# A change to a kernel

A Trainium2 kernel in raw Bass. Each change is traced through the code before it is run; then its result is given, and at the end why.

## The inputs

From the reference program:

~~~python
kernel_name = 'mk_early_fusion_d1_tok_img2048_r4_1f2298'
~~~

The reference program's inputs, by name, type and shape:

~~~text
x: float32 [8, 256, 64, 2]
txt: float32 [8, 128, 512]
L0_tok_log_dt: float32 [256]
L0_tok_log_w_real: float32 [256, 64]
L0_tok_w_imag: float32 [256, 64]
L0_attn_W_to_kv: float32 [128, 512]
L0_attn_W_compress: float32 [64, 128]
L0_attn_ln_gamma: float32 [64]
L0_attn_ln_beta: float32 [64]
L0_attn_W_q_comp: float32 [64, 64]
L0_attn_W_kv_comp: float32 [128, 64]
L0_attn_W_comp2lat: float32 [128, 64]
L0_attn_W_out_res: float32 [512, 128]
L0_attn_b_out_res: float32 [512]
L0_ffn_gate_weight: float32 [8, 512]
L0_ffn_gate_w: float32 [8, 352, 512]
L0_ffn_up_w: float32 [8, 352, 512]
L0_ffn_down_w: float32 [8, 512, 352]
L0_ffn_sh_gate_w: float32 [704, 512]
L0_ffn_sh_up_w: float32 [704, 512]
L0_ffn_sh_down_w: float32 [512, 704]
~~~

## The kernel

This version passes the check below. Parts that the changes do not touch are left out, as marked.

~~~python
from contextlib import ExitStack
import concourse.bass as bass
import numpy as np
from concourse import mybir
F32 = mybir.dt.float32
I32 = mybir.dt.int32
U32 = mybir.dt.uint32
F16 = mybir.dt.float16
ALU = mybir.AluOpType
ACT = mybir.ActivationFunctionType
AX = mybir.AxisListType
P = 128
B, H, N, D = 8, 256, 64, 512
TXT = 128
S = H + TXT
TB = S // P
NT = B * TB
ROWS = B * S
DC = 64
E, EG = 8, 4
F = 352
KC = D // P
FCH = [0, P, F - P]
BLK = 2 * KC * F + len(FCH) * D
NSH = 2
NB = NSH + E
SLOT_TILES = (2 * ROWS + E * (P - 1)) // P
# ... lines 28 to 32 left out
SCALE = DC**-0.5
# ... lines 34 to 38 left out
X_SCALE = 2.0**11
W_SCALE = 2.0**8
# ... lines 41 to 46 left out
GCH, UCH = 6, 5
# ... lines 48 to 53 left out
GATE_UNITS, UP_UNITS, HALF_M = (0, 2, 4, 5, 7, 9), (1, 3, 4, 6, 8, 10), 2
# ... lines 55 to 59 left out
class Steps:
    def __init__(self, sem, names, looped=False):
        self.sem, self.names, self.looped, self.done = sem, list(names), looped, 0
        assert len(set(self.names)) == len(self.names)
    def at(self, name, i=0):
        n = self.names.index(name) + 1
        if not self.looped:
            return n
        return (i + 1) * len(self.names) + n
    def last(self, i=0):
# ... lines 70 to 76 left out
def columns(items):
    cols, at = {}, 0
    for name, width in items:
        cols[name] = (at, at + width)
        at += width
    return cols, at
# ... lines 83 to 89 stand in the diff
    ("k_rot", P), ("v", P), ("gamma", 1), ("beta", 1), ("bias", D),
])
SIN_PI = 3.1415925
LIM = 0.5 - 2e-7
C1 = 6.28125
C2 = round((TWO_PI - C1) * 2**21) / 2**21
# ... lines 96 to 103 left out
def early_table():
    real = (np.arange(P) < HALF)[:, None]
    return fill(EARLY, NEARLY, {"phase": np.where(real, 0.0, -0.25), "half_pi": np.pi / 2, "half_pi_low": SIN_PI / 2})
def rope_table():
    dim = np.arange(0, DC, 2, dtype=np.float32) / np.float32(DC)
    inv = np.float32(1.0) / np.power(np.float32(10000.0), dim, dtype=np.float32)
    ang = (np.arange(S, dtype=np.float32)[:, None] * inv[None, :]).astype(np.float64)
    cos, sin = np.cos(ang).T, np.sin(ang).T
    p = np.arange(P)[:, None]
    return fill(ROPE, NROPE, {
        "cos": np.concatenate([cos] * 4), "sin": np.concatenate([-sin, sin, -sin, sin]),
        "mask": np.where(np.arange(P)[None, :] > p, NEG, 0.0),
    })
def late_table():
    p = np.arange(P)[:, None]
# ... lines 119 to 130 stand in the diff
        def sb(name, shape, dt=F32):
            return ctx.enter_context(nc.sbuf_tensor(name, shape, dt))
        def sem(name):
            return ctx.enter_context(nc.semaphore(name))
        def steps(name, names, looped=False):
            return Steps(sem(name), names, looped)
# ... lines 137 to 140 left out
        gate_T = sb("gate_T", [P, KC * E])
        PS = ctx.enter_context(nc.psum_tensor("PS", [P, 8, 512], F32))
# ... lines 143 to 151 left out
        def lc(name):
            return late[:, LATE[name][0]:LATE[name][1]]
        ident = lc("ident")
        XT1_AT = NB * BLK - 3 * D
        HT0 = XT1_AT - NT * D
        htok = cut(big, HT0, NT, D)
# ... lines 158 to 167 left out
        MAG_B, CR, CI = cut(big, 0, Q), cut(big, 3 * Q, Q), cut(big, R2 + 9 * Q, Q)
        MAG_ZW = PS.rearrange("p b x -> p (b x)")
# ... lines 170 to 214 left out
        BASE, RHOB = cut(work, 12 * H, 3 * H), cut(work, 16 * H, 3 * H)
        DT, EW, WI, S_, KS, TH, SH, CH, RZ, RW, RHO, R, X1, X2 = (
            SA[0], SA[1], SA[2], SA[3], SA[4], SA[5], SA[6], SA[7], BASE[:, 0:H], BASE[:, H:2 * H], RHOB[:, 2 * H:3 * H], BASE[:, 2 * H:3 * H], SA[8], SA[9])
# ... lines 218 to 241 left out
        def tok_scalar(act):
            act.wait_ge(set_v.sem, set_v.at("xf2"))
            act.activation(XTH, XF, ACT.Tanh, scale=0.5).then_inc(set_a.now("xt"), 1)
            act.wait_ge(set_v.sem, set_v.at("rho"))
            act.activation(TH, RHO, ACT.Tanh, scale=0.5).then_inc(set_a.now("th"), 1)
            act.wait_ge(set_v.sem, set_v.at("rho64"))
            for j in range(AW):
                last = act.activation(by_8(MAG_ZW)[:, :, j], RHOB[:, 0:2 * H], ACT.Exp, scale=float(j))
            last.then_inc(set_a.now("mag_zw"), 1)
            act.wait_ge(set_v.sem, set_v.at("r2"))
            act.wait_ge(s_early, 16)
            act.activation(SH, R, ACT.Sin, scale=SIN_PI).then_inc(set_a.now("sh"), 1)
            act.activation(CH, R, ACT.Sin, scale=SIN_PI, bias=ec("half_pi_low")).then_inc(set_a.now("ch"), 1)
            act.wait_ge(set_v.sem, set_v.at("fw"))
            for g in GROUPS:
                for j in range(AW):
                    out = by_8(TURN[:, g * Q:(g + 1) * Q])[:, :, j]
                    if g == 2:
                        last = act.activation(out, R, ACT.Identity, scale=float(j), bias=ec("phase"))
                    else:
                        last = act.activation(out, (RZ, RW)[g], ACT.Copy, scale=float(j))
                last.then_inc(set_a.now(f"t{g}"), 1)
            for g in GROUPS:
                part = slice(g * Q, (g + 1) * Q)
                act.wait_ge(set_v.sem, set_v.at(f"gt{g}"))
                act.activation(SIN[:, part], KT[:, part], ACT.Sin, scale=(2 if g == 2 else -2) * SIN_PI).then_inc(set_a.now(f"sin{g}"), 1)
                act.activation(TURN[:, part], KT[:, part], ACT.Abs).then_inc(set_a.now(f"abs{g}"), 1)
                act.wait_ge(set_a.sem, set_a.at(f"abs{g}"))
                act.activation(COS[:, part], TURN[:, part], ACT.Sin, scale=-2 * SIN_PI, bias=ec("half_pi")).then_inc(set_a.now(f"cos{g}"), 1)
            for j in range(AW):
                last = act.activation(by_8(MAG_B)[:, :, j], RHO, ACT.Exp, scale=float(j))
            last.then_inc(set_a.now("mag_b"), 1)
            act.wait_ge(s_par, 16)
            act.wait_ge(set_g.sem, set_g.at("wsum"))
            for x, part, mean in (("kv", pc("to_kv"), ec("centre_kv")), ("c", pc("compress_T"), ec("centre_c"))):
                act.activation(part, part, ACT.Copy, accum_out=mean).then_inc(wb_a.now(x + "_sum"), 1)
                act.wait_ge(wb_a.sem, wb_a.at(x + "_sum"))
                act.activation(mean, mean, ACT.Copy, scale=-1.0 / (D if x == "kv" else DC)).then_inc(wb_a.now(x + "_mean"), 1)
# ... lines 280 to 353 left out
        def tok_vector(dve):
            v = nc.vector
            def own():
                dve.wait_ge(set_v.sem, set_v.last())
# ... lines 358 to 376 left out
            v.tensor_scalar(XTH.bitcast(I32), XK, 127.0, 2.0**23, ALU.add, ALU.mult).then_inc(set_v.now("xbits"), 1)
# ... lines 378 to 422 left out
            v.tensor_tensor(X2, TH, X2, ALU.subtract).then_inc(set_v.now("t2"), 1)
            own()
            v.tensor_tensor(X2, X2, X1, ALU.subtract).then_inc(set_v.now("er"), 1)
            v.scalar_tensor_tensor(X3, SH, 2.0, CH, ALU.mult, ALU.mult).then_inc(set_v.now("t3"), 1)
# ... lines 427 to 429 left out
            v.tensor_tensor(X1, X3, WI, ALU.mult).then_inc(set_v.now("p1"), 1)
# ... lines 431 to 515 left out
        def turn_y(pe, k):
# ... lines 517 to 519 left out
            for x in range(4):
                mm = pe.transpose(PS[:, 4 + k % 4, x * P:(x + 1) * P], Y[:, 4 * k + x, :], ident)
# ... lines 522 to 533 left out
        CN = alloc(PAIRS, 3, 2 * DC)
        KROT, TQ, TK, VS, OT = alloc(S), alloc(S), alloc(S), alloc(3, P), alloc(S)
        CSQ = alloc(2 * 6, DC)
        WO = alloc(D)
# ... lines 538 to 542 left out
        XS = [cut(big, (3 + k) * D, D).bitcast(F16) for k in range(3)]
        P_AT = [0, P, 3 * P]
        T_AT = [0, 3 * P, 5 * P]
        WEIGHTS16 = big[:].bitcast(F16)
# ... lines 547 to 550 left out
            return cut(work, at, *dims)
        ST, MV, RS, VT, CVAR, CRS = small(NT, 6), small(NT, 2), small(NT), small(NT), small(NT), small(NT)
        NMAX, NMS, SUM, RSUM = small(2, 3), small(2, 3), small(2, 3), small(2, 3)
        NORM, NB_MAX, KSC, OSC = small(MCH), small(6), small(1), small(1)
        LOG = small(NT, E)
        R3 = lambda: small(NT, E)
# ... lines 557 to 562 stand in the diff
        NTILE, TINCL, BASE = small(E), small(E), small(E)
        SL, SLT, PAY = small(2, NT), small(2, NT), small(2 * NT, 2)
        IDX = SLT.bitcast(U32)
        ident16 = small(P // 2).bitcast(F16)
        EXPT, EOFF = small(SLOT_TILES), small(SLOT_TILES).bitcast(I32)
        SLOTS = small(SLOT_TILES, 2)
        G_NUM = [small(2).bitcast(U32) for _ in range(4)]
        S_NUM = [small(2).bitcast(U32) for _ in range(2)]
        GATE16 = small(KC * E).bitcast(F16)
# ... lines 572 to 577 left out
        AC = [small(F).bitcast(F16) for _ in range(2)]
        XT = [small(D) for _ in range(2)]
        SG = [small(F) for _ in range(2)]
        AT = [small(3 * P).bitcast(F16) for _ in range(2)]
        YO = [small(D) for _ in range(2)]
        assert st_at[0] <= WORK
        EXPC = cut(work, sc_at, SLOT_TILES, E)
# ... lines 585 to 587 left out
        X16, XT16 = [x.bitcast(F16) for x in X], [x.bitcast(F16) for x in XT]
        def x_turned(tile, at):
            return tile[:, at:at + 3 * D].bitcast(F16).rearrange("p (t k x) -> p t k x", t=3, k=2 * KC)
# ... lines 591 to 594 left out
        A_HIGH, A_LOW = (cut(work, ro_at + 3 * D + k * GCH * S // 2, GCH * S // 2).bitcast(F16).rearrange("p (m x) -> p m x", m=GCH) for k in range(2))
# ... lines 596 to 605 left out
        x2_d, slots_d, out_d = a["x2"], a["slots"], a["out"]
        s_zero, s_padz, s_pad, s_gate16, s_id16 = (sem(n) for n in ("s_zero", "s_padz", "s_pad", "s_gate16", "s_id16"))
# ... lines 608 to 635 left out
        lg_x, lg_high, lg_low, lg_logit, lg_read = (sem(f"lg_{n}") for n in ("x", "high", "low", "logit", "read"))
        ff_p, ff_silu, ff_mul, ff_hi, ff_lo, ff_add = (sem(f"ff_{n}") for n in ("p", "silu", "mul", "hi", "lo", "add"))
# ... lines 638 to 661 left out
        def out_weights(pe):
            pe.wait_ge(set_g.sem, set_g.at("wsum"))
            pe.wait_ge(tr_a.sem, tr_a.at(f"bank{2 * B - 1}"))
            pe.matmul(PS[:, 7, :], pc("lat_2"), pc("out_res_T"), start=True, stop=True).then_inc(cm_p.now("wo"), 1)
# ... lines 666 to 668 left out
        def copy_compressed(act, p):
            act.wait_ge(cm_p.sem, cm_p.at(f"c{p}"))
            for half in range(2):
                bank = PS[:, C_BANK[p] + half, 0:3 * DC]
                act.activation(CN[:, p, half, :], bank[:, 0:2 * DC], ACT.Copy)
                last = act.activation(CN[:, p, 2, half * DC:(half + 1) * DC], bank[:, 2 * DC:3 * DC], ACT.Copy)
            last.then_inc(cm_a.now(f"cn{p}"), 1)
# ... lines 676 to 683 left out
        def own_ln():
            nc.vector.wait_ge(ln_v.sem, ln_v.last())
# ... lines 686 to 701 left out
        def cn_groups(p0, p1):
            return CN[:, p0:p1].rearrange("p q k (b d) -> p (q k b) d", d=DC)
        def squares(dve, g, p0, p1):
            v, at = nc.vector, slice(p0 * 6, p1 * 6)
            cn, sq = cn_groups(p0, p1), CSQ[:, 0:6 * (p1 - p0), :]
            dve.wait_ge(cm_a.sem, cm_a.at(f"cn{p1 - 1}"))
# ... lines 708 to 711 left out
            for p in range(p0, p1):
# ... lines 713 to 715 left out
        def scale_c(dve, g, p0, p1):
            at = slice(p0 * 6, p1 * 6)
            dve.wait_ge(ln_g.sem, ln_g.at(f"crs_{g}"))
            cn = cn_groups(p0, p1)
            nc.vector.tensor_tensor(cn, cn, CRS[:, at].unsqueeze(2).broadcast_to([P, (p1 - p0) * 6, DC]), ALU.mult).then_inc(
# ... lines 721 to 733 left out
        def c_scale(pool, g, p0, p1):
            at = slice(p0 * 6, p1 * 6)
            pool.wait_ge(ln_v.sem, ln_v.at(f"vc{p1 - 1}"))
            pool.tensor_tensor(CRS[:, at], CVAR[:, at], lc("minus_half")[:, at], ALU.pow).then_inc(ln_g.now(f"crs_{g}"), 1)
# ... lines 738 to 741 left out
        def gpsimd_prologue(pool):
            pool.wait_ge(tr_p.sem, tr_p.at("bank0"))
            pool.wait_ge(s_late, 16)
            pool.tensor_copy(ident16, ident).then_inc(s_id16, 1)
            pool.wait_ge(s_gate, 16)
            high, low = GATE16[:, 0:KC * E], GATE16[:, KC * E:2 * KC * E]
            pool.tensor_tensor(gate_T[:], gate_T[:], lc("w_scale").broadcast_to([P, KC * E]), ALU.mult).then_inc(s_gate16, 1)
            pool.wait_ge(s_gate16, 1)
            pool.tensor_copy(high, gate_T[:]).then_inc(s_gate16, 1)
            pool.wait_ge(s_gate16, 2)
# ... lines 752 to 763 stand in the diff
        LAST_FROM = LATE_PIECES.index((0, 0))
        SPLITS = SHARED_PIECES + len(LATE_PIECES)
        LATE_COUNT = [0] * (B * SH_UNITS)
        for n in range(43, B * SH_UNITS):
            u = UNITS[n][1]
            if n < 86:
                count_here = 0 if u in UP_UNITS else 2 if u >= MCH else 1
                LATE_COUNT[n] = min(count_here, LATE_PIECES.index((8, 0)) - PIECES - sum(LATE_COUNT))
            elif n < 94:
# ... lines 773 to 780 left out
        FIRST_OF = {block: SHARED_PIECES + LATE_PIECES.index((block, 0)) for block in (0, 1, 4, 5, 6, 7, 8)}
        def piece_of(q):
            return LATE_PIECES[q - SHARED_PIECES]
        def expert_of(block):
            return block if block < SHARED_BLOCK else block - NSH
        def piece_in(q):
            if q < SHARED_PIECES:
                return a["shared"][:, q * SP_COLS:(q + 1) * SP_COLS]
            block, k = piece_of(q)
            return a["weights"][expert_of(block)][:, k * PIECE:(k + 1) * PIECE]
        def piece_out(q, part):
# ... lines 792 to 794 left out
            block, k = piece_of(q)
            at = (2 * block + part) * BLK + k * PIECE
# ... lines 797 to 806 left out
        PLACES = [place(q) for q in range(SPLITS)]
        AHEAD = tuple(range(5, SHARED_PIECES)) + tuple(range(SHARED_PIECES + 4, SPLITS))
        def ahead(q):
            last = max((k for k in range(q) if PLACES[k] == PLACES[q]), default=q - 5)
# ... lines 811 to 833 left out
        def split(act, q):
# ... lines 835 to 857 left out
            act.activation(piece_out(q, 0), stage(q), ACT.Copy, scale=W_SCALE).then_inc(sp_high, 1)
        def split_low(dve, q):
# ... lines 860 to 862 left out
            nc.vector.scalar_tensor_tensor(piece_out(q, 1), stage(q), W_SCALE, piece_out(q, 0), ALU.mult, ALU.subtract).then_inc(sp_low, 1)
        def norms(pe):
            pe.wait_ge(nm_square, MCH)
            pe.wait_ge(wb_a.sem, wb_a.at("wb"))
            pe.matmul(PS[:, 7, 0:MCH], lc("ones"), NORM, start=True, stop=True).then_inc(nb_p, 1)
        def bound(dve):
            v = nc.vector
            def own():
                dve.wait_ge(nb_v.sem, nb_v.last())
            m = lambda k: NB_MAX[:, k:k + 1]
            dve.wait_ge(nb_p, 1)
            gate = PS[:, 7, 0:GATE_UNITS[-1] + 1]
            v.tensor_reduce(m(0), gate, AX.X, ALU.max).then_inc(nb_v.now("gmax"), 1)
# ... lines 876 to 881 left out
        def bound_scales(dve):
            v, m = nc.vector, lambda k: NB_MAX[:, k:k + 1]
            dve.wait_ge(nb_g.sem, nb_g.at("root"))
            v.tensor_scalar(KSC, m(5), TOP / D / (X_SCALE * W_SCALE), None, ALU.mult).then_inc(nb_v.now("ksc"), 1)
            v.scalar_tensor_tensor(OSC, m(4), D / TOP / W_SCALE, m(5), ALU.mult, ALU.mult).then_inc(nb_v.now("osc"), 1)
        def bound_root(pool):
            pool.wait_ge(nb_v.sem, nb_v.at("t_min"))
            pool.tensor_tensor(NB_MAX[:, 5:6], NB_MAX[:, 4:5], lc("minus_half")[:, 0:1], ALU.pow).then_inc(nb_g.now("root"), 1)
        def moments(dve, i, h):
# ... lines 891 to 897 left out
            dve.wait_ge(xm_v.sem, xm_v.last())
            v.tensor_scalar(RS[:, at], MV[:, at, 1], LN_EPS, X_SCALE**-2, ALU.add, ALU.mult).then_inc(did("m_eps"), 1)
        def deviation(pool, i, h):
            t0 = i * 6 + 3 * "ab".index(h)
            pool.wait_ge(xm_v.sem, xm_v.at(f"m_eps{i}{h}"))
            pool.tensor_tensor(RS[:, t0:t0 + 3], RS[:, t0:t0 + 3], lc("minus_half")[:, 0:3], ALU.pow).then_inc(xm_g.now(f"rs{i}{h}"), 1)
# ... lines 904 to 949 left out
        def ffn_tensor(pe, n0, n1):
            for n in range(n0, n1):
# ... lines 952 to 958 left out
                if u < MCH:
                    for c in range(KC):
                        at = 2 * SHARED0 + (u * KC + c) * P
                        high, low = (WEIGHTS16[:, at + part * NSH * BLK:at + part * NSH * BLK + P] for part in range(2))
# ... lines 963 to 979 left out
        def ffn_scalar(act, n0, n1):
            for n in range(n0, n1):
                b, u = UNITS[n]
                if u in GATE_UNITS:
# ... lines 984 to 992 left out
                    act.activation(SG_SH[g % 2][rows_of(m), :], PS[0:P // 2 if m == HALF_M else P, bank_of(n), 0:S], ACT.Silu,
                                   scale=1 / (X_SCALE * W_SCALE)).then_inc(ff_silu, 1)
# ... lines 995 to 1027 left out
        def read_logits(dve, k):
            dve.wait_ge(lg_logit, k + 1)
            b = LOGIT_ORDER[k]
            nc.vector.tensor_copy(LOG[:, 3 * b:3 * b + 3, :].rearrange("p t e -> p (t e)"), PS[:, 7, 0:3 * E]).then_inc(lg_read, 1)
# ... lines 1032 to 1070 left out
        def turn_probs(pe, i, bt):
            pe.wait_ge(at_a.sem, at_a.at(f"exp{bt}0_{i}"))
# ... lines 1073 to 1092 left out
        def out_tensor(pe, i):
            if i == 0:
                pe.wait_ge(cm_a.sem, cm_a.at("wo"))
            pe.wait_ge(at_a.sem, at_a.at(f"oT{i}"))
            for w in W6:
# ... lines 1098 to 1101 left out
                pe.matmul(PS[:, w % 3, :], OT[half, tb * P:(tb + 1) * P], WO[half, :], start=True, stop=True).then_inc(
# ... lines 1103 to 1106 left out
        def attn_tensor(pe):
# ... lines 1108 to 1128 left out
            pe.wait_ge(cm_a.sem, cm_a.at("wo"))
# ... lines 1130 to 1188 left out
        def own_at(dve):
            dve.wait_ge(at_v.sem, at_v.last())
# ... lines 1191 to 1433 left out
        def attn_gpsimd(pool):
# ... lines 1435 to 1455 left out
            pool.wait_ge(s_scat, 16 * 2 * NT)
            pool.dma_start(SLOTS.rearrange("p t c -> p (t c)").bitcast(U32), slots_d.rearrange("(p t) c -> p (t c)", p=P)).then_inc(
                s_slots, 16)
        def slot_writes(pool, n0, n1):
            for n in range(n0, n1):
                if n == 0:
                    pool.wait_ge(s_slots0, 16)
                    pool.wait_ge(ro_v.sem, ro_v.at("w1"))
# ... lines 1464 to 1466 left out
        def q_scalar(act, i):
            act.wait_ge(at_p.sem, at_p.at(f"ct{i}"))
            act.activation(CH_T, PS[:, 3, 0:S], ACT.Identity, scale=pc("gamma"), bias=pc("beta")).then_inc(at_a.now(f"chT{i}"), 1)
# ... lines 1470 to 1472 left out
        def exp_scalar(act, i):
            for bt in range(2):
                act.wait_ge(at_v.sem, at_v.at(f"nms{bt}_{i}"))
                for tb in (1, 2, 0):
                    act.activation(PR[bt][:, P_AT[tb]:P_AT[tb] + (tb + 1) * P], score(bt, tb), ACT.Exp,
                                   scale=SCALE, bias=NMS[:, bt, tb:tb + 1], accum_out=SUM[:, bt, tb:tb + 1]).then_inc(
                        at_a.now(f"exp{bt}{tb}_{i}"), 1)
# ... lines 1480 to 1499 left out
        def attn_scalar(act):
# ... lines 1501 to 1511 left out
                copy_turned(act, k)
            splits(act, 5, 6)
            copy_turned(act, 13)
            exp_scalar(act, 0)
            copy_turned(act, 15)
# ... lines 1517 to 1523 stand in the diff
            out_scalar(act, 0)
            splits(act, 7, 9)
            q_scalar(act, 1)
            rows_high(act, 0)
            splits(act, 9, 10)
# ... lines 1529 to 1603 left out
            act.wait_ge(ro_v.sem, ro_v.at("lsub"))
            act.activation(SC, SC, ACT.Exp, scale=1 / (X_SCALE * W_SCALE)).then_inc(ro_a.now("exp"), 1)
            ffn_splits(act, 63, B * SH_UNITS)
        def attn_sync(sp):
            def load(b, x, s):
                for t in range(3):
                    r = 3 * b + t
                    sp.wait_ge(s_x2[r % 3], 16 * (r // 3 + 1))
                    sp.dma_start_transpose(x[:, t], x2_d[r * P:(r + 1) * P, :]).then_inc(s, 16)
            def store_rows(b):
                for t in range(3 * b, 3 * b + 3):
                    sp.wait_ge(lg_low, t + 1)
                    sp.dma_start(x2_d[t * P:(t + 1) * P, :], XS[t % 3]).then_inc(s_x2[t % 3], 16)
            def store(b):
                for t in range(3):
                    sp.wait_ge(ff_add, 3 * b + t + 1)
                    sp.dma_start(out_d[(3 * b + t) * P:(3 * b + t + 1) * P, :], htile(b // 2, b % 2 * 3 + t)).then_inc(s_out[b], 16)
# ... lines 1621 to 1656 left out
            for t in range(4, SLOT_TILES):
                turn_rows(sp, t)
        def turn_rows(sp, t):
# ... lines 1660 to 1666 left out
                sp.wait_ge(ff_p, B * SH_UNITS)
            if t >= 4:
                sp.wait_ge(routed.up, t - 3)
            sp.dma_start_transpose(XT16[u].rearrange("p (k x) -> p k x", k=2 * KC), X16[u]).then_inc(s_xr[u], 16)
        ro_v = steps("ro_v", [
            "lmax", "lsub", "sum", "rsum", "score", "gs"]
# ... lines 1673 to 1679 stand in the diff
            nc.vector.wait_ge(ro_v.sem, ro_v.last())
        def did(name):
            return ro_v.now(name)
        def over(x, n):
            return x.unsqueeze(2).broadcast_to([P, NT, n])
        s_second = SEL[:, :, 0:EG]
        def route_logits():
# ... lines 1687 to 1689 left out
            nc.vector.tensor_tensor(SC, LOG, over(TMAX, E), ALU.subtract).then_inc(did("lsub"), 1)
        def pick(key, values, n, rank, best, sel, tmp):
# ... lines 1692 to 1694 left out
            nc.vector.tensor_tensor(tmp, values, over(best, n), ALU.is_equal).then_inc(did("eq_" + key), 1)
            own()
            nc.vector.tensor_tensor(tmp, tmp, lc(rank).unsqueeze(1).broadcast_to([P, NT, n]), ALU.mult).then_inc(did("rk_" + key), 1)
# ... lines 1698 to 1700 left out
            nc.vector.tensor_tensor(sel, tmp, over(TMAX, n), ALU.is_equal).then_inc(did("sel_" + key), 1)
            own()
            nc.vector.scalar_tensor_tensor(values, sel, -2.0, values, ALU.mult, ALU.add).then_inc(did("out_" + key), 1)
        def route_scores():
            nc.vector.wait_ge(ro_a.sem, ro_a.at("exp"))
# ... lines 1706 to 1710 left out
            nc.vector.tensor_tensor(SC, SC, over(M1, E), ALU.mult).then_inc(did("score"), 1)
            own()
            nc.vector.tensor_reduce(GS, SC.rearrange("p t (g e) -> p (t g) e", g=EG), AX.X, ALU.max).then_inc(did("gs"), 1)
        def route_groups_1():
            pick("g", GS, EG, "rank_g", M0, GSEL, GT)
        def route_groups_2():
            pick("h", GS, EG, "rank_g", M0, s_second, GT)
# ... lines 1718 to 1720 left out
            nc.vector.tensor_tensor(MS.rearrange("p t (g e) -> p (t g) e", g=EG), SC.rearrange("p t (g e) -> p (t g) e", g=EG),
                            GSEL.rearrange("p t g -> p (t g)").unsqueeze(2).broadcast_to([P, NT * EG, E // EG]),
                            ALU.mult).then_inc(did("ms"), 1)
        def route_experts_1():
            pick("0", MS, E, "rank_e", M0, SEL0, TMP)
        def route_experts_2():
            pick("1", MS, E, "rank_e", M1, SEL1, TMP)
            own()
            nc.vector.tensor_tensor(SEL, SEL0, SEL1, ALU.add).then_inc(did("sel"), 1)
        def route_counts():
            nc.vector.wait_ge(ro_p.sem, ro_p.at("count"))
            own()
            nc.vector.tensor_copy(TOT, PS[:, 7, NT * E:2 * NT * E].rearrange("p (t e) -> p e t", e=E)).then_inc(did("tot"), 1)
            nc.vector.tensor_copy(MS.rearrange("p t e -> p (t e)"), PS[:, 7, 0:NT * E]).then_inc(did("before"), 1)
            own()
            flat = lambda x: x.rearrange("p e t -> p (e t)")
            nc.vector.tensor_tensor_scan(flat(INCL), lc("scan"), flat(TOT), 0.0, ALU.mult, ALU.add).then_inc(did("incl"), 1)
            own()
            nc.vector.tensor_scalar(NTILE, INCL[:, :, NT - 1], 1.0 / P, 0.5 - 1.0 / (2 * P), ALU.mult, ALU.add).then_inc(did("nt"), 1)
# ... lines 1740 to 1744 left out
            nc.vector.tensor_tensor_scan(TINCL, lc("one_e"), NTILE, 0.0, ALU.mult, ALU.add).then_inc(did("tincl"), 1)
# ... lines 1746 to 1749 left out
        def route_slots():
# ... lines 1751 to 1753 left out
            nc.vector.tensor_tensor(INCL, INCL, BASE.unsqueeze(2).broadcast_to([P, E, NT]), ALU.add).then_inc(did("exclb"), 1)
            own()
            nc.vector.tensor_tensor(SC, MS, INCL.rearrange("p e t -> p t e"),
                            ALU.add).then_inc(did("slot"), 1)
# ... lines 1758 to 1762 left out
        def route_table():
# ... lines 1764 to 1766 left out
            nc.vector.tensor_scalar(SLT, SLT, MAGIC, None, ALU.add).then_inc(did("t2"), 1)
            own()
            nc.vector.tensor_scalar(SLT, SLT, MAGIC, None, ALU.subtract).then_inc(did("t3"), 1)
            own()
            nc.vector.tensor_scalar(SL, SL, float(SLOT_TILES), None, ALU.mult).then_inc(did("i56"), 1)
            own()
            nc.vector.scalar_tensor_tensor(IDX, SLT, 1.0 - P * SLOT_TILES, SL, ALU.mult, ALU.add).then_inc(did("idx"), 1)
            for k in range(2):
                nc.vector.tensor_copy(PAY[:, k * NT:(k + 1) * NT, 0].bitcast(U32), lc("token")).then_inc(did(f"tok{k}"), 1)
            for k, m in enumerate((M0, M1)):
                own()
                nc.vector.tensor_copy(PAY[:, k * NT:(k + 1) * NT, 1], m).then_inc(did(f"w{k}"), 1)
        def route_offsets():
            own()
            nc.vector.tensor_tensor(EXPC[0:1], lc("slot_tile")[0:1].unsqueeze(2).broadcast_to([1, SLOT_TILES, E]),
                            TINCL[0:1].unsqueeze(1).broadcast_to([1, SLOT_TILES, E]), ALU.is_ge).then_inc(did("cmp"), 1)
            own()
            nc.vector.tensor_reduce(EXPT[0:1], EXPC[0:1], AX.X, ALU.add).then_inc(did("exp"), 1)
# ... lines 1785 to 1791 stand in the diff
            nc.vector.tensor_tensor(EXPT[0:1], EXPT[0:1], past, ALU.add).then_inc(did("block"), 1)
            own()
            nc.vector.tensor_tensor(EXPT[0:1], EXPT[0:1], last, ALU.add).then_inc(did("block7"), 1)
            own()
            nc.vector.tensor_scalar(EOFF[0:1], EXPT[0:1], float(2 * BLK), None, ALU.mult).then_inc(did("eoff"), 1)
        def count(pe):
            pe.wait_ge(ro_v.sem, ro_v.at("sel"))
            sel = SEL.rearrange("p t e -> p (t e)")
            pe.matmul(PS[:, 7, 0:NT * E], lc("before"), sel, start=True, stop=True)
            pe.matmul(PS[:, 7, NT * E:2 * NT * E], lc("ones"), sel, start=True, stop=True).then_inc(ro_p.now("count"), 1)
        class Moe:
            def __init__(self, name, tiles, nb, per, head):
                self.tiles, self.nb, self.units = tiles, nb, tiles * nb
                self.per, self.head = per, head
                self.tt = per // nb
                self.turns = (self.units - head) // per
                assert head + self.turns * per + 1 == self.units and self.tt % 2 == 0
                (self.gate, self.up, self.down, self.aturn, self.silu, self.acopy, self.mul,
                 self.top, self.top2, self.inv, self.high, self.low, self.y) = (sem(f"{name}_{k}") for k in (
                     "gate", "up", "down", "aturn", "silu", "acopy", "mul",
                     "top", "top2", "inv", "high", "low", "y"))
            def run(self, eng, slot, between=None):
                for c in range(self.head):
                    slot(0, c)
                    if between is not None:
                        between(c)
                with eng.Fori(0, self.turns) as i:
                    for c in range(self.head, self.head + self.per):
                        slot(i, c)
                slot(self.turns, self.head)
            def unit(self, i, c):
                return i * self.per + c
            def tile(self, i, t):
                return i * self.tt + t
            def from_(self, i, c, n):
                return not isinstance(i, int) or c >= n
# ... lines 1828 to 1834 stand in the diff
            nb = m.nb
            def passes(out, x_high, x_low, w_high, w_low, start, stop):
                pe.matmul(out, x_high, w_high, start=start, stop=False)
                pe.matmul(out, x_high, w_low, start=False, stop=False)
                return pe.matmul(out, x_low, w_high, start=False, stop=stop)
            def product(i, c, k, wo):
                bank, done = ((GB[c % 2], m.gate), (UB[c % 2], m.up))[k]
                x = XT16[c % 4]
                for ch in range(KC):
                    at = (k * KC + ch) * F
                    mm = passes(PS[:, bank, 0:F], x[:, ch * P:(ch + 1) * P], x[:, (KC + ch) * P:(KC + ch + 1) * P],
                                wo(at, F, P), wo(BLK + at, F, P), ch == 0, ch == KC - 1)
                mm.then_inc(done, 1)
            def turn_a(i, c):
                u = c % 2
                pe.wait_ge(m.low, m.unit(i, c + 1))
                if m.from_(i, c, 1):
                    pe.wait_ge(m.acopy, m.unit(i, c))
                for part in range(2):
                    for j, at in enumerate(FCH):
                        to = (part * len(FCH) + j) * P
                        mm = pe.transpose(PS[:, TBK, :].bitcast(F16)[:, to:to + P], AC[u][:, part * F + at:part * F + at + P], ident16)
                mm.then_inc(m.aturn, 1)
            def down(i, c):
                u = c % 2
                wo = offset(pe, i, c)
                pe.wait_ge(m.acopy, m.unit(i, c + 1))
                if m.from_(i, c, 2):
                    pe.wait_ge(m.y, m.unit(i, c - 1))
                for j in range(len(FCH)):
                    at = 2 * KC * F + j * D
                    high, low = (AT[u][:, (part * len(FCH) + j) * P:(part * len(FCH) + j + 1) * P] for part in range(2))
                    mm = passes(PS[:, OB[u], :], high, low, wo(at, D, P), wo(BLK + at, D, P), j == 0, j == len(FCH) - 1)
                mm.then_inc(m.down, 1)
            def slot(i, c):
                wo = offset(pe, i, c)
                pe.wait_ge(x_sem[c % 4], (i + c // 4 + 1) * 16)
                if m.from_(i, c, 2):
# ... lines 1873 to 1884 stand in the diff
            nb = m.nb
            def copy_a(i, c):
                act.wait_ge(m.aturn, m.unit(i, c + 1))
# ... lines 1888 to 1917 stand in the diff
                dve.wait_ge(m.mul, m.unit(i, c + 1))
                if m.from_(i, c, 2):
                    dve.wait_ge(m.y, m.unit(i, c - 1))
                v.tensor_reduce(top, a, AX.X, ALU.max, apply_absolute_value=True).then_inc(m.top, 1)
                dve.wait_ge(m.top, m.unit(i, c + 1))
                v.tensor_scalar(top, top, 1 / TOP, TINY, ALU.mult, ALU.max).then_inc(m.top2, 1)
                dve.wait_ge(m.top2, m.unit(i, c + 1))
                if m.from_(i, c, 2):
                    dve.wait_ge(m.high, m.unit(i, c - 1))
                v.reciprocal(inv, top).then_inc(m.inv, 1)
                dve.wait_ge(m.inv, m.unit(i, c + 1))
# ... lines 1929 to 1940 stand in the diff
        def at_tile(x, i, t):
            return x[:, t + i * routed.tt:t + i * routed.tt + 1] if isinstance(i, int) else x[:, bass.ds(i * routed.tt + t, 1)]
# ... lines 1943 to 1949 stand in the diff
            def numbers(i, t):
                x = SLOTS.rearrange("p t c -> p (t c)").bitcast(U32)
                return x[:, 2 * t:2 * t + 2] if isinstance(i, int) else x[:, bass.ds(i * 8 + t * 2, 2)]
            def gather(i, t):
                u = t % 4
                if t >= 4:
                    pool.wait_ge(s_xr[u], (i + t // 4) * 16)
                pool.tensor_copy(G_NUM[u], numbers(i, t)).then_inc(s_gi, 1)
                pool.wait_ge(s_gi, i * 4 + (t + 1))
                pool.sem_inc(s_go, 1)
                pool.indirect_dma_start(X16[u], None, x2_d, bass.IndirectOffsetOnAxis(ap=G_NUM[u][:, 0:1], axis=0)).then_inc(
# ... lines 1961 to 1978 stand in the diff
            gather(0, 0)
            gather(0, 1)
            pool.wait_ge(ff_p, after(B - 1, MCH - 1))
            for t in range(2, ahead):
                gather(0, t)
            for b in range(B):
# ... lines 1985 to 1988 left out
            turns = (SLOT_TILES - ahead - 4) // 4
            with pool.Fori(0, turns) as i:
                for t in range(4, 8):
                    gather(i, t + ahead)
                    scatter(i, t)
            for t in range(4 * turns + 4, SLOT_TILES):
# ... lines 1995 to 2001 stand in the diff
                if k == 0:
                    act.wait_ge(s_nine, 16)
                at = 2 * LAST_BLOCK * BLK + k * PIECE
                act.activation(big16[:, at:at + PIECE], big[:, SHARED0 + k * PIECE:SHARED0 + (k + 1) * PIECE], ACT.Copy, scale=W_SCALE).then_inc(nine_high, 1)
        def nine_vector(dve, i, c):
            k = c - NINE_FROM
            if 0 <= k < PIECES:
                at = 2 * LAST_BLOCK * BLK + k * PIECE
                dve.wait_ge(nine_high, k + 1)
                nc.vector.scalar_tensor_tensor(big16[:, at + BLK:at + BLK + PIECE], big[:, SHARED0 + k * PIECE:SHARED0 + (k + 1) * PIECE], W_SCALE,
                                               big16[:, at:at + PIECE], ALU.mult, ALU.subtract).then_inc(nine_low, 1)
        block = ctx.enter_context(nc.Block())
        @block.sync
# ... lines 2015 to 2017 left out
        @block.scalar
        def _(act):
# ... lines 2020 to 2022 left out
            act.dma_start(big[:, SHARED0:SHARED0 + BLK], a["weights"][E - 1]).then_inc(s_nine, 16)
            moe_scalar(act, routed, nine_scalar)
        @block.gpsimd
# ... lines 2026 to 2029 left out
        @block.vector
        def _(dve):
# ... lines 2032 to 2034 left out
            moe_vector(dve, routed, routed_result, nine_vector)
        @block.tensor
        def _(pe):
            tok_tensor(pe)
            attn_tensor(pe)
            pe.wait_ge(ro_v.sem, ro_v.at("eoff"))
            low_done(pe, SPLITS - 1)
            def between(c):
                if c == 0:
                    pe.wait_ge(ff_add, NT)
                elif c == routed.head - 1:
# ... lines 2046 to 2054 stand in the diff
    def twice(w):
        t = np.zeros((2 * DC, 2 * DC), w.dtype)
        t[:DC, :DC] = w
        t[DC:, DC:] = w
        return t
    def chunks(w):
        return w.T.reshape(KC, P, -1).transpose(1, 0, 2)
    def block(gate, up, down):
        d = np.zeros((len(FCH) * P, D), down.dtype)
        d[:2 * P], d[5 * P - F:] = down.T[:2 * P], down.T[2 * P:]
        return np.concatenate([chunks(gate).reshape(P, -1), chunks(up).reshape(P, -1),
                               d.reshape(len(FCH), P, D).transpose(1, 0, 2).reshape(P, -1)], 1)
    def shared_block():
        gate, up, down = (x[f"L0_ffn_sh_{k}_w"] for k in ("gate", "up", "down"))
        half = np.concatenate([gate[UCH * P:], up[UCH * P:]], 0)
        order = []
        for m in range(UCH):
            if m == HALF_M:
                order.append(half)
            order += [gate[m * P:(m + 1) * P], up[m * P:(m + 1) * P]]
        both_T = np.concatenate(order, 0).T.reshape(KC, P, MCH, P).transpose(1, 2, 0, 3).reshape(P, -1)
        last = np.concatenate([np.zeros((P // 2, D), down.dtype), down.T[UCH * P:]], 0)
        d = np.insert(down.T[:UCH * P].reshape(UCH, P, D), HALF_M, last, 0).transpose(1, 0, 2).reshape(P, -1)
        return np.concatenate([both_T, d], 1)
    wq, wk, wv = x["L0_attn_W_q_comp"], x["L0_attn_W_kv_comp"][:DC], x["L0_attn_W_kv_comp"][DC:]
    rot = (np.arange(DC) + DC // 2) % DC
    order = np.arange(H).reshape(2, NCHUNK, HC // 2).transpose(1, 0, 2).reshape(-1)
    c = x["x"][:, order].transpose(2, 1, 0, 3)
    out = {
# ... lines 2084 to 2088 left out
        "gate_T": chunks(x["L0_ffn_gate_weight"]).reshape(P, KC * E),
        "shared": shared_block(),
        "weights": np.stack([block(x["L0_ffn_gate_w"][n], x["L0_ffn_up_w"][n], x["L0_ffn_down_w"][n]) for n in range(E)]),
        "early": early_table(), "late": late_table(), "rope": rope_table(), "pad": pad_table(),
# ... lines 2093 to 2111 left out
~~~

## The check

Each version is built for the chip and then run in the instruction-level simulator with its race detector on. The run must end, and the outputs must be finite and agree with the reference within bounds. A version can fail by a data race, a semaphore race, a deadlock, NaN or inf, wrong values, a read of memory that it has not written, or a refusal by the build. The simulator fills memory that was never written with NaN and refuses most reads of bytes that still belong to an earlier tile. The race detector takes semaphore waits and drains, with what follows from them, as order. Queue order serves between TensorE's matmuls and transposes, except in the row-tile case below; on another engine it does not order a compute instruction's write after an earlier compute instruction's read, whatever the distance. It also counts as data races, when nothing orders them, two engines on one PSUM bank and 32-partition quadrant, reads included; two matmuls from different row tiles of one tiling mode into one bank and quadrant; and two Pool instructions in which different Q7 cores both read or both write the same 16 partitions, the cores being counted from each operand's start partition. A wait on an engine's compute instruction covers its earlier compute instructions. Most reads of SBUF or PSUM bytes last written under another tensor's name are refused, padding included.

## Change 1, to the kernel above

~~~diff
--- before.py
+++ after.py
@@ -83,7 +83,7 @@
 EARLY, NEARLY = columns([("phase", 1), ("half_pi", 1), ("half_pi_low", 1), ("centre_kv", 1), ("centre_c", 1)])
 ROPE, NROPE = columns([("cos", S), ("sin", S), ("mask", P)])
 LATE, NLATE = columns([
-    ("ident", P), ("before", P), ("ones", P), ("rank_g", EG), ("rank_e", E), ("one_e", E), ("slot_tile", SLOT_TILES), ("token", NT), ("scan", E * NT), ("minus_half", NT), ("w_scale", 1),
+    ("ident", P), ("before", P), ("ones", P), ("rank_g", EG), ("rank_e", E), ("one_e", E), ("slot_tile", SLOT_TILES), ("others", SLOT_TILES), ("token", NT), ("scan", E * NT), ("minus_half", NT), ("w_scale", 1),
 ])
 PAR, NPAR = columns([
     ("to_kv", D), ("compress_T", DC), ("out_res_T", D), ("lat_2", 2 * DC), ("q", P), ("q_rot", P), ("k", P),
@@ -119,12 +119,12 @@
     return fill(LATE, NLATE, {
         "ident": np.eye(P), "before": p < np.arange(P)[None, :], "ones": 1.0,
         "rank_g": EG - np.arange(EG), "rank_e": E - np.arange(E), "one_e": 1.0,
-        "slot_tile": np.arange(SLOT_TILES), "token": np.arange(NT)[None, :] * P + p,
+        "slot_tile": np.arange(SLOT_TILES), "others": (np.arange(SLOT_TILES) + 1) // 2 * 16, "token": np.arange(NT)[None, :] * P + p,
         "scan": np.tile(np.arange(NT) > 0, E), "minus_half": -0.5, "w_scale": W_SCALE,
     })
 def pad_table():
     pad = np.zeros((P, SLOT_TILES, 2), np.uint32)
-    pad[:, :, 0] = ROWS + np.arange(P)[:, None]
+    pad[:, :, 0] = ROWS + np.arange(P)[:, None] + np.arange(SLOT_TILES) % 2 * P
     return pad.reshape(P, -1)
 def build(nc, a):
     with ExitStack() as ctx:
@@ -557,6 +557,7 @@
         sc_at = st_at[0]
         SC, MS, SEL0, SEL1, SEL, TMP = R3(), R3(), R3(), R3(), R3(), R3()
         GS, GT, GSEL = small(NT, EG), small(NT, EG), small(NT, EG)
+        LANDED = GS.rearrange("p t g -> p (t g)")[:, 0:SLOT_TILES].bitcast(I32)
         M01, TMAX = small(2, NT), small(NT)
         M0, M1 = M01[:, 0, :], M01[:, 1, :]
         TOT, INCL = small(E, NT), small(E, NT)
@@ -752,12 +753,13 @@
             pool.tensor_tensor(low, gate_T[:], high, ALU.subtract).then_inc(s_gate16, 1)
             pool.memset(WO, 0.0).then_inc(s_zero, 1)
             pool.wait_ge(s_zero, 1)
-            pool.dma_start(x2_d[ROWS:ROWS + P, :], WO.bitcast(F16)).then_inc(s_padz, 16)
-            pool.dma_start(out_d[ROWS:ROWS + P, :], WO).then_inc(s_padz, 16)
+            for at in (ROWS, ROWS + P):
+                pool.dma_start(x2_d[at:at + P, :], WO.bitcast(F16)).then_inc(s_padz, 16)
+                pool.dma_start(out_d[at:at + P, :], WO).then_inc(s_padz, 16)
             pool.dma_start(slots_d.rearrange("(p t) c -> p (t c)", p=P), a["pad"]).then_inc(s_slots0, 16)
             c_scale(pool, 0, 0, 1)
             bias(pool, 0)
-            pool.wait_ge(s_padz, 32)
+            pool.wait_ge(s_padz, 64)
             pool.sem_inc(s_pad, 1)
         LATE_PIECES = [(block, k) for block in (1, 6, 4, 5, 7) for k in range(PIECES)]
         LATE_PIECES += [(8, k) for k in range(3)] + [(0, k) for k in range(PIECES)] + [(8, k) for k in range(3, PIECES)]
@@ -1517,7 +1519,7 @@
             probs_scalar(act, 0, 0)
             probs_scalar(act, 0, 1)
             act.wait_ge(cm_p.sem, cm_p.at("wo"))
-            act.wait_ge(s_padz, 32)
+            act.wait_ge(s_padz, 64)
             act.activation(WO, PS[:, 7, :], ACT.Copy).then_inc(cm_a.now("wo"), 1)
             splits(act, 6, 7)
             copy_compressed(act, 2)
@@ -1673,7 +1675,7 @@
             + [f"{x}{k}" for k in "gh" for x in ("max_", "eq_", "rk_", "mrk_", "sel_", "out_")] + ["gsel", "ms"]
             + [f"{x}{k}" for k in "01" for x in ("max_", "eq_", "rk_", "mrk_", "sel_", "out_")] + ["sel"]
             + ["tot", "before", "incl", "nt", "nt2", "nt3", "tincl", "base", "base2", "excl", "exclb", "slot"]
-            + ["p0", "r0", "p1", "r1", "t", "t2", "t3", "i56", "idx", "tok0", "tok1", "w0", "w1", "cmp", "exp", "expc", "exp2", "exp7", "block", "block7", "eoff"])
+            + ["p0", "r0", "p1", "r1", "t", "t2", "t3", "i56", "idx", "tok0", "tok1", "w0", "w1", "cmp", "exp", "expc", "same", "landed", "exp2", "exp7", "block", "block7", "eoff"])
         ro_a = steps("ro_a", ["exp"])
         ro_p = steps("ro_p", ["count"])
         def own():
@@ -1785,7 +1787,10 @@
             own()
             nc.vector.tensor_scalar(EXPT[0:1], EXPT[0:1], float(E - 1), None, ALU.min).then_inc(did("expc"), 1)
             own()
-            past, last = EXPC[0:1, :, 0], EXPC[0:1, :, 1]
+            past, last, same = EXPC[0:1, :, 0], EXPC[0:1, :, 1], EXPC[0:1, 1:, 2]
+            nc.vector.tensor_tensor(same, EXPT[0:1, 1:], EXPT[0:1, 0:SLOT_TILES - 1], ALU.is_equal).then_inc(did("same"), 1)
+            own()
+            nc.vector.scalar_tensor_tensor(LANDED[0:1, 1:], same, -16.0, lc("others")[0:1, 1:], ALU.mult, ALU.add).then_inc(did("landed"), 1)
             nc.vector.tensor_scalar(past, EXPT[0:1], float(SHARED_BLOCK), float(NSH), ALU.is_ge, ALU.mult).then_inc(did("exp2"), 1)
             nc.vector.tensor_scalar(last, EXPT[0:1], float(E - 1), float(LAST_BLOCK - E + 1 - NSH), ALU.is_ge, ALU.mult).then_inc(did("exp7"), 1)
             own()
@@ -1828,7 +1833,8 @@
         routed = Moe("ro", SLOT_TILES, 1, 4, 11 + (SLOT_TILES - 4) % 4)
         s_x, s_xr = [sem(f"s_x{u}") for u in range(4)], [sem(f"s_xr{u}") for u in range(4)]
         s_nine, nine_high, nine_low = sem("s_nine"), sem("nine_high"), sem("nine_low")
-        s_gi, s_si, s_add, s_added, s_go = (sem(n) for n in ("s_gi", "s_si", "s_add", "s_added", "s_go"))
+        s_gi, s_si, s_go = (sem(n) for n in ("s_gi", "s_si", "s_go"))
+        s_add = [sem(f"s_add{u}") for u in range(2)]
         GB, UB, TBK, OB = (1, 2), (3, 4), 5, (6, 7)
         big16 = big[:].bitcast(F16)
         def moe_tensor(pe, m, offset, x_sem, between=None):
@@ -1873,12 +1879,13 @@
                     pe.wait_ge(m.silu, m.unit(i, c - 1))
                     pe.wait_ge(m.mul, m.unit(i, c - 1))
                 product(i, c, 0, wo)
+                if m.from_(i, c, 2):
+                    down(i, c - 2)
+                product(i, c, 1, wo)
                 if m.from_(i, c, 1):
                     turn_a(i, c - 1)
-                product(i, c, 1, wo)
-                if m.from_(i, c, 1):
-                    down(i, c - 1)
             m.run(pe, slot, between)
+            down(m.turns, m.head - 1)
             turn_a(m.turns, m.head)
             down(m.turns, m.head)
         def moe_scalar(act, m, split=None):
@@ -1888,30 +1895,32 @@
                 if m.from_(i, c, 2):
                     act.wait_ge(m.down, m.unit(i, c - 1))
                 act.activation(AT[c % 2], PS[:, TBK, :].bitcast(F16)[:, 0:2 * len(FCH) * P], ACT.Copy).then_inc(m.acopy, 1)
-            def slot(i, c):
+            def high(i, c):
                 u = c % 2
-                act.wait_ge(m.gate, m.unit(i, c + 1))
-                if m.from_(i, c, 2):
-                    act.wait_ge(m.low, m.unit(i, c - 1))
-                act.activation(SG[u], PS[:, GB[u], 0:F], ACT.Silu, scale=1 / (X_SCALE * W_SCALE)).then_inc(m.silu, 1)
-                if m.from_(i, c, 1):
-                    copy_a(i, c - 1)
                 act.wait_ge(m.inv, m.unit(i, c + 1))
                 if m.from_(i, c, 2):
                     act.wait_ge(m.aturn, m.unit(i, c - 1))
                 act.activation(AC[u][:, 0:F], SG[u], ACT.Copy, scale=ARC[:, u:u + 1]).then_inc(m.high, 1)
+            def slot(i, c):
+                if m.from_(i, c, 2):
+                    copy_a(i, c - 2)
+                act.wait_ge(m.gate, m.unit(i, c + 1))
+                if m.from_(i, c, 2):
+                    act.wait_ge(m.low, m.unit(i, c - 1))
+                act.activation(SG[c % 2], PS[:, GB[c % 2], 0:F], ACT.Silu, scale=1 / (X_SCALE * W_SCALE)).then_inc(m.silu, 1)
+                if m.from_(i, c, 1):
+                    high(i, c - 1)
                 if split is not None and isinstance(i, int):
                     split(act, i, c)
             m.run(act, slot)
+            copy_a(m.turns, m.head - 1)
+            high(m.turns, m.head)
             copy_a(m.turns, m.head)
         def moe_vector(dve, m, result, split=None, between=None):
             v = nc.vector
             def slot(i, c):
                 u = c % 2
                 a, top, inv = SG[u], AMX[:, u:u + 1], ARC[:, u:u + 1]
-                if m.from_(i, c, 2):
-                    dve.wait_ge(m.down, m.unit(i, c - 1))
-                    result(dve, i, c - 2)
                 dve.wait_ge(m.silu, m.unit(i, c + 1))
                 dve.wait_ge(m.up, m.unit(i, c + 1))
                 v.scalar_tensor_tensor(a, a, 1 / (X_SCALE * W_SCALE * W_SCALE), PS[:, UB[u], 0:F], ALU.mult, ALU.mult).then_inc(m.mul, 1)
@@ -1929,12 +1938,14 @@
                 dve.wait_ge(m.high, m.unit(i, c + 1))
                 v.scalar_tensor_tensor(AC[u][:, F:2 * F], a, inv, AC[u][:, 0:F], ALU.mult, ALU.subtract).then_inc(
                     m.low, 1)
+                if m.from_(i, c, 1):
+                    dve.wait_ge(m.down, m.unit(i, c))
+                    result(dve, i, c - 1)
                 if split is not None and isinstance(i, int):
                     split(dve, i, c)
             m.run(dve, slot, between)
-            for c in (m.head - 1, m.head):
-                dve.wait_ge(m.down, m.unit(m.turns, c + 1))
-                result(dve, m.turns, c)
+            dve.wait_ge(m.down, m.unit(m.turns, m.head + 1))
+            result(dve, m.turns, m.head)
         def routed_offset(pe, i, c):
             wo = pe.value_load(at_tile(EOFF[0:1], i, c), min_val=0, max_val=(NB - 2) * 2 * BLK)
             return lambda at, width, k: big16[0:k, bass.ds(wo + at, width)]
@@ -1943,7 +1954,7 @@
         def routed_result(dve, i, t):
             u = t % 2
             if routed.from_(i, t, 2):
-                dve.wait_ge(s_added, routed.tile(i, t))
+                dve.wait_ge(s_add[u], (i * (routed.tt // 2) + t // 2) * 16)
             nc.vector.tensor_scalar(YO[u], PS[:, OB[u], :], AMX[:, u:u + 1], at_tile(SLOTS[:, :, 1], i, t), ALU.mult,
                                     ALU.mult).then_inc(routed.y, 1)
         def routed_gpsimd(pool):
@@ -1961,18 +1972,23 @@
                     s_x[u], 16)
             def scatter(i, t):
                 u = t % 2
+                if t >= 2:
+                    pool.wait_ge(s_add[u], (i * 2 + t // 2) * 16)
                 pool.tensor_copy(S_NUM[u], numbers(i, t)).then_inc(s_si, 1)
-                if t >= 1:
-                    pool.wait_ge(s_add, (i * 4 + t) * 16)
-                pool.sem_inc(s_added, 1)
+                if 1 <= t < 3:
+                    pool.wait_ge(s_add[1 - u], (t + 1) // 2 * 16)
+                elif t >= 3:
+                    at = LANDED[0:1, t:t + 1] if isinstance(i, int) else LANDED[0:1, bass.ds(i * 4 + t, 1)]
+                    pool.wait_ge(s_add[1 - u], pool.value_load(at, min_val=16, max_val=16 * SLOT_TILES))
                 pool.wait_ge(s_si, i * 4 + (t + 1))
                 pool.wait_ge(routed.y, i * 4 + (t + 1))
                 pool.sem_inc(s_go, 1)
                 pool.indirect_dma_start(out_d, bass.IndirectOffsetOnAxis(ap=S_NUM[u][:, 0:1], axis=0), YO[u], None,
-                                        compute_op=ALU.add).then_inc(s_add, 16)
+                                        compute_op=ALU.add).then_inc(s_add[u], 16)
             ahead = 5
             pool.wait_ge(s_slots, 16)
             pool.wait_ge(s_pad, 1)
+            pool.wait_ge(ro_v.sem, ro_v.at("landed"))
             low_done(pool, SHARED_PIECES + LAST_FROM - 1)
             for u in range(3):
                 pool.wait_ge(s_x2[u], B * 16)
@@ -1995,7 +2011,8 @@
                 if t + ahead < SLOT_TILES:
                     gather(0, t + ahead)
                 scatter(0, t)
-            pool.wait_ge(s_add, SLOT_TILES * 16)
+            for u in range(2):
+                pool.wait_ge(s_add[u], (SLOT_TILES + 1 - u) // 2 * 16)
         def nine_scalar(act, i, c):
             k = c - NINE_FROM
             if 0 <= k < PIECES:
@@ -2046,9 +2063,9 @@
                     pe.wait_ge(nine_low, PIECES)
             moe_tensor(pe, routed, routed_offset, s_xr, between)
 def declare(nc, a):
-    a["x2"] = nc.dram_tensor("x2_dram", (ROWS + P, 2 * D), F16, kind="Internal").ap()
+    a["x2"] = nc.dram_tensor("x2_dram", (ROWS + 2 * P, 2 * D), F16, kind="Internal").ap()
     a["slots"] = nc.dram_tensor("slots_dram", (SLOT_TILES * P, 2), U32, kind="Internal").ap()
-    a["out"] = nc.dram_tensor("out_dram", (ROWS + P, D), F32, kind="ExternalOutput").ap()
+    a["out"] = nc.dram_tensor("out_dram", (ROWS + 2 * P, D), F32, kind="ExternalOutput").ap()
 def layouts(x):
     def both(t):
         return np.concatenate([t, t], 0)
~~~

### Trace

1. Hunks in order.
- LATE gains "others" (SLOT_TILES columns) and its values. Pad rows now add `np.arange(SLOT_TILES) % 2 * P`.
- `LANDED` is an int32 view of GS.
- The zero stores cover two pad blocks, and `s_padz` is waited at 64 (Pool, ACT).
- ro_v gains "same" and "landed", with their two VectorE instructions.
- `s_add` becomes two semaphores, and `s_added` goes.
- PE slot: down(c-2) moves between the two products, and turn_a(c-1) goes to the end. ACT: copy_a(c-2), silu(c), high(c-1). DVE: result(c-1) goes to the end.
- `routed_result` waits on `s_add[u]`. The scatter waits are rewritten, one of them with a loaded register.
- x2 and out grow by P rows.

2. Numbers: B=8, S=384, NT=24, ROWS=3072, SLOT_TILES=(6144+1016)//128=55. head = 11+51%4 = 14, per=tt=4, turns=(55-14)//4=10, and 14+40+1=55 satisfies the assert. GS has 24*4=96 columns, so a 55-wide LANDED fits. "others" costs 220 bytes per partition, which is small.

3. Pad rows. The largest index is 3072+127+128=3327, inside ROWS+256=3328. The loop over `(ROWS, ROWS + P)` zeroes both blocks in x2 and in out. Four DMAs give 64, and both printed waits say 64, so ACT overwrites WO only after all four have read it. The final host slicing of `out` is left out; it already had to drop P rows.

4. VectorE "same"/"landed". EXPT[0:1,1:] and EXPT[0:1,0:54] are [1,54], and so is EXPC[0:1,1:,2]. EXPT was clamped at "expc" and `own()` follows. Columns 0 and 1 of EXPC are past and last; column 2 is separate. "block" rewrites EXPT only after a later `own()`, which covers the reads. The order of did() names is expc, same, landed, exp2, as in the list. All operands start at partition 0. An fp32 calculation with a 32-bit integer output is already the form of "idx".

5. Does anything else use GS's bytes? EXPC spans 55*8=440 columns from sc_at, across SC, MS and part of SEL0; GS starts 6*192=1152 columns in. The last printed use of GS is "out_h", well before on the same engine and under later own() waits. XT16 is indexed by c%4 while the printed XT has two tiles, so two more are placed in left-out lines; where they lie cannot be told.

6. Pool reading LANDED. `pool.wait_ge(ro_v.sem, ro_v.at("landed"))` precedes every scatter. t=0 reads nothing, t=1 and 2 use constants, and t>=3 loads columns 3..54, all written by "landed". Values lie between 16 (t=3, same) and 27*16=432, within the bounds 16 and 880.

7. Scatter counts. For tile T, others=(T+1)//2*16: T=1 gives 16 (tile 0), T=2 gives 16 (tile 1), T=3 gives 32 (0,2), T=30 gives 15*16 (odd tiles to 29). With same, 16 less drops only T-1. The own-parity wait `(i * 2 + t // 2) * 16` gives T=4: 32 (0,2) and, with i=10, t=7 (T=47): 23*16 (odd to 45). The final waits are 28*16 and 27*16; there are 28 even and 27 odd tiles.

8. Can different increments meet one wait? DMA T on s_add[u] is issued only after T-2's full 16, so one DMA per semaphore is in flight and only the full 16 ends it. Where "same" lowers the value, Pool had already seen that count before issuing T-1. The warning in the Trainium skill's DMA page about two in-flight DMAs sharing a semaphore therefore does not bite.

9. Can scatters T-1 and T add into one row at once? That page says an accumulate beside another access of the same bytes loses additions. Overlap happens only for equal experts; SEL0 and SEL1 name distinct experts, so a token occurs once per expert. Pads differ by tile parity. T-3 had finished before T-1 went out, and T-2 is waited directly. The rows are disjoint. A detector taking the whole DRAM tensor as the footprint would object; the slot writes into slots_d have their printed wait, `16 * 2 * NT`, at the end, but whether they are serialised inside is left out.

10. YO and S_NUM. routed_result waits `(i * 2 + t // 2) * 16` on s_add[u]: tile 13 gets 6*16, tiles 1..11 odd, so the scatter of 11 has read YO[1]. S_NUM[u] is copied after the same count on Pool.

11. PE order, first trips. Slot 0: g0,u0. Slot 1: g1,u1,turn0. Slot 2: g2,down0,u2,turn1. turn0 needs low0, which needs high0, issued in ACT slot 1 after silu1, which needs gate1: already issued. down0 needs acopy0, at the start of ACT slot 2, after aturn0. DVE slot 1 ends with result0, needing down0 in PE slot 2 behind g2; g2 needs silu and mul at 1, both done. u2 stands behind down0 only. No cycle.

12. Middle and last trips. In Fori c=14..17, down(i,c-2) at i=0, c=14 is tile 12; the head ended on down 11. The last slot (10,14) is tile 54: it does down 52, turn 53; then down 53, turn 54, down 54. ACT's tail: copy 53, high 54, copy 54. DVE's tail: slot 54 does result 53, then result 54. Each order is met by its producer.

13. Buffers and banks. GB and UB: reuse two tiles later waits silu and mul at c-1. TBK: turn_a(c) waits acopy>=c. OB: down(c) waits y>=c-1, hence result(c-2). AT: copy_a(c) waits down>=c-1. AC: high(c) waits aturn>=c-1. SG: silu(c) waits low>=c-1, and low(c-2) had waited high(c-2). AMX: the reduce at slot c follows y>=c-1, issued in slot c-1. ARC: that same y wait covers low(c-2), an earlier DVE instruction.

14. The ninth block. PE stops after slot 13 until nine_low reaches PIECES. nine_vector now runs at the end of DVE slot c, which needs high(c), that is gate(c+1) from PE slot c+1. If the last piece fell at c=13, PE and DVE would wait on each other. NINE_FROM and PIECES are left out. head is 11 plus a remainder of 3, so a schedule that must fit head=11 ends by c=10, needing only PE slot 11. The danger stays conditional on an unseen constant.

15. Pool's new wait on "landed" stands before the first gathers. PE reaches moe only after "eoff", and the printed waits of route_offsets need no gather. Placement of the call is left out.

16. Weighing. No printed line gives a failure. The riskiest new access is the overlapping accumulate of neighbouring tiles, closed by the `same` test with the parity pad rows. Remaining doubt: the ninth-block timing (deadlock) and hidden aliases of GS. The forecast is a pass.

Verdict before the run: it passes the check (chance of passing: 77 in 100).

### Result

The version passed the check. It also gave the right result on a Trainium2 chip.

## Why change 1 passed

A near version failed with a data race:

~~~text
RaceCondition: Single-core race (core 0)
READ(out_dram) without proper synchronization with prior op WRITE(out_dram) that updates s_add0 to 432, but this READ only waited on s_add0 >= 416. Both are SDMA packets (numbered per (queue, engine) ring, over the whole run, in the order their producers registered them): prior is packet #159 on SWDGE queue 0 (qPoolDynamic) engine 8; current is packet #160 on SWDGE queue 0 (qPoolDynamic) engine 8: same ring (engine 8), but no packet from #159 up to (not including) #160 carries DMB, and a bit on the later packet itself orders nothing before it. Remedy: DMB on the earlier packet (or one between  [cut]
[cut]
~~~

From that version to this one:

~~~diff
--- before.py
+++ after.py
@@ -125,5 +125,5 @@
 def pad_table():
     pad = np.zeros((P, SLOT_TILES, 2), np.uint32)
-    pad[:, :, 0] = ROWS + np.arange(P)[:, None]
+    pad[:, :, 0] = ROWS + np.arange(P)[:, None] + np.arange(SLOT_TILES) % 2 * P
     return pad.reshape(P, -1)
 def build(nc, a):
@@ -754,10 +754,11 @@
             pool.memset(WO, 0.0).then_inc(s_zero, 1)
             pool.wait_ge(s_zero, 1)
-            pool.dma_start(x2_d[ROWS:ROWS + P, :], WO.bitcast(F16)).then_inc(s_padz, 16)
-            pool.dma_start(out_d[ROWS:ROWS + P, :], WO).then_inc(s_padz, 16)
+            for at in (ROWS, ROWS + P):
+                pool.dma_start(x2_d[at:at + P, :], WO.bitcast(F16)).then_inc(s_padz, 16)
+                pool.dma_start(out_d[at:at + P, :], WO).then_inc(s_padz, 16)
             pool.dma_start(slots_d.rearrange("(p t) c -> p (t c)", p=P), a["pad"]).then_inc(s_slots0, 16)
             c_scale(pool, 0, 0, 1)
             bias(pool, 0)
-            pool.wait_ge(s_padz, 32)
+            pool.wait_ge(s_padz, 64)
             pool.sem_inc(s_pad, 1)
         LATE_PIECES = [(block, k) for block in (1, 6, 4, 5, 7) for k in range(PIECES)]
@@ -1519,5 +1520,5 @@
             probs_scalar(act, 0, 1)
             act.wait_ge(cm_p.sem, cm_p.at("wo"))
-            act.wait_ge(s_padz, 32)
+            act.wait_ge(s_padz, 64)
             act.activation(WO, PS[:, 7, :], ACT.Copy).then_inc(cm_a.now("wo"), 1)
             splits(act, 6, 7)
@@ -2063,7 +2064,7 @@
             moe_tensor(pe, routed, routed_offset, s_xr, between)
 def declare(nc, a):
-    a["x2"] = nc.dram_tensor("x2_dram", (ROWS + P, 2 * D), F16, kind="Internal").ap()
+    a["x2"] = nc.dram_tensor("x2_dram", (ROWS + 2 * P, 2 * D), F16, kind="Internal").ap()
     a["slots"] = nc.dram_tensor("slots_dram", (SLOT_TILES * P, 2), U32, kind="Internal").ap()
-    a["out"] = nc.dram_tensor("out_dram", (ROWS + P, D), F32, kind="ExternalOutput").ap()
+    a["out"] = nc.dram_tensor("out_dram", (ROWS + 2 * P, D), F32, kind="ExternalOutput").ap()
 def layouts(x):
     def both(t):
~~~

The easiest place to break is the scatter that no longer waits for its predecessor. `scalar_tensor_tensor(LANDED[0:1, 1:], same, -16.0, ...)` drops the wait on tile T-1 when both tiles have one expert. Their real rows are disjoint, because a token picks an expert at most once. Padding rows are kept apart only by `np.arange(SLOT_TILES) % 2 * P`, with the second block zeroed and `out` grown to `ROWS + 2 * P`. T-2 has the same parity and is waited for in full on `s_add[u]`.

The near version gives every tile the pad rows `ROWS + np.arange(P)`. Its message fits tiles 52 and 53. Tile 52 is the 27th even tile and brings `s_add0` to 27*16 = 432. Tile 53 has `others` 54//2*16 = 432, and `same` lowers it to 416. The pair follows from these counts; that the shared bytes are padding rows is likely, since the differing lines move only those rows.

The deciding rule is in the Trainium skill's DMA page and agrees with the message: an accumulate beside another access of the same bytes needs the earlier DMA's semaphore, and one ring does not order them. Any effect of the near version on a chip is not run.

The trace in hindsight. Step 9 decided it: equal experts mean disjoint token rows, "Pads differ by tile parity", and T-2 is waited directly. Steps 7 and 8 hold on recount: 28 even and 27 odd tiles, and tile 52's own-parity wait is already 26*16 = 416. 

The result settles three doubts in the simulator: step 9's fear of a whole-tensor footprint, step 5's hidden aliases of `GS`, and step 14's deadlock. Step 14 rested on the left-out `NINE_FROM` and `PIECES`, with a guess from head=11. Steps 3, 5, 9 and 15 also left points to unprinted lines.

To carry over. When a change lets two accumulating scatters be in flight together on a condition, check that every row of both is distinct under it, padding rows included, and that any earlier scatter sharing those rows is still waited for in full.
